# A change to a kernel

A Trainium2 kernel in raw Bass. Each change is traced through the code before it is run; then its result is given, and at the end why.

## The inputs

From the reference program:

~~~python
kernel_name = 'mk_gps_d2_gnn_r16_a4d18e'
~~~

The reference program's inputs, by name, type and shape:

~~~text
x: float32 [3125, 256]
src: int32 [50000]
dst: int32 [50000]
edge_attr_384: float32 [50000, 384]
L0_gnn_Wq: float32 [256, 256]
L0_gnn_bq: float32 [256]
L0_gnn_Wk: float32 [256, 256]
L0_gnn_bk: float32 [256]
L0_gnn_Wv: float32 [256, 256]
L0_gnn_bv: float32 [256]
L0_gnn_Wskip: float32 [256, 256]
L0_gnn_bskip: float32 [256]
L0_gnn_Wgate: float32 [1, 768]
L0_gnn_bgate: float32 [1]
L0_gnn_ln_w: float32 [256]
L0_gnn_ln_b: float32 [256]
L0_gnn_prelu_a: float32 []
L0_mix_Wqkv: float32 [256, 768]
L0_mix_Wproj: float32 [256, 256]
L0_mix_bproj: float32 [256]
L0_mix_ln_g: float32 [256]
L0_mix_ln_b: float32 [256]
L0_mix_Wg1: float32 [256, 64]
L0_mix_bg1: float32 [64]
L0_mix_Wg2: float32 [64, 256]
L0_mix_bg2: float32 [256]
L0_ffn_Wr: float32 [256, 8]
L0_ffn_br: float32 [8]
L0_ffn_W1: float32 [8, 256, 256]
L0_ffn_b1: float32 [8, 256]
L0_ffn_g1: float32 [8, 256]
L0_ffn_be1: float32 [8, 256]
L0_ffn_m1: float32 [8, 256]
L0_ffn_v1: float32 [8, 256]
L0_ffn_W2: float32 [8, 256, 256]
L0_ffn_b2: float32 [8, 256]
L0_ffn_g2: float32 [8, 256]
L0_ffn_be2: float32 [8, 256]
L0_ffn_m2: float32 [8, 256]
L0_ffn_v2: float32 [8, 256]
L0_ffn_Wo: float32 [8, 256, 256]
L0_ffn_bo: float32 [8, 256]
L1_gnn_W_edge: float32 [256, 384]
L1_gnn_b_edge: float32 [256]
L1_gnn_W_node: float32 [256, 256]
L1_gnn_b_node: float32 [256]
L1_gnn_base_weight: float32 [256, 256]
L1_gnn_spline_weight: float32 [256, 256, 7]
L1_gnn_spline_scaler: float32 [256, 256]
L1_mix_w_qkv: float32 [768, 256, 5]
L1_mix_bn_gamma: float32 [768]
L1_mix_bn_beta: float32 [768]
L1_mix_w_dw: float32 [768, 1, 5]
L1_mix_w_pw: float32 [768, 32, 1]
L1_mix_w_res: float32 [256, 512, 1]
L1_mix_b_res: float32 [256]
L1_ffn_W1: float32 [256, 1024]
L1_ffn_b1: float32 [1024]
L1_ffn_Wg: float32 [1024, 8]
L1_ffn_bg: float32 [8]
L1_ffn_Wd: float32 [8, 1024, 256]
L1_ffn_bd: float32 [8, 256]
~~~

## The kernel

This version passes the check below. Parts that the changes do not touch are left out, as marked.

~~~python
from contextlib import ExitStack
import numpy as np
import concourse.bass as bass
from concourse import mybir
from concourse.alu_op_type import AluOpType as ALU
F32 = mybir.dt.float32
I32 = mybir.dt.int32
BF16 = mybir.dt.bfloat16
ACT = mybir.ActivationFunctionType
AX = mybir.AxisListType
P = 128
N = 3125
NT = -(-N // P)
NP = NT * P
F = 256
FT = F // P
U = 5
TU = NT // U
CW = NP // 10
NC = NP // CW
E = 50000
G = 2
UN = 4
ROW_TILES = 4
ET = -(-E // P) + G
ET += -ET % ROW_TILES
EP = ET * P
# ... lines 28 to 32 left out
LINES = 64
# ... lines 34 to 39 stand in the diff
ED = 384
EC = ED // P
BIG = 1.0e30
LN_EPS = 1e-5
# ... lines 44 to 55 left out
        self.eng, self.sem, self.n, self.base = eng, sem, 0, 0
# ... lines 57 to 67 left out
        self.nc, self.name, self.ctx = nc, name, ExitStack()
# ... lines 69 to 72 left out
    def sb(self, name, shape, dt=F32):
        return self.ctx.enter_context(self.nc.sbuf_tensor(f"{self.name}_{name}", shape, dt))
    def gather_sem(self, name):
        return self.nc.alloc_semaphore(f"{self.name}_{name}")
    def sem(self, name):
        return self.ctx.enter_context(self.nc.semaphore(f"{self.name}_{name}"))
# ... lines 79 to 82 left out
        def _(sp):
            start = used[0]
            for i, n in enumerate(used):
                if i + 1 == len(used) or used[i + 1] != n + 1:
                    sp.sem_clear(range(start, n + 1))
                    start = used[i + 1] if i + 1 < len(used) else None
# ... lines 89 to 99 left out
def layer_norm(nc, name, src, rows, cols, ident, banks, spread=None):
# ... lines 101 to 105 left out
        transposed, copied, own = st.sem("transposed"), st.sem("copied"), st.sem("own")
# ... lines 107 to 127 left out
            def _(pe):
                for tt in range(TU):
                    for u in range(U):
                        pe.wait_ge(rows_ready, tt * U + u + 1)
                        pe.wait_ge(copied, (tt * U + u) * FT + FT)
                        for f in range(FT):
                            nc.tensor.transpose(banks[u][:, f * P:(f + 1) * P],
                                                rows[:, bass.ds(tt * U + u, 1), f * P:(f + 1) * P],
                                                ident[:]).then_inc(transposed, 1)
            @block.scalar
            def _(act):
                act.sem_inc(copied, U * FT)
                act.wait_ge(var_ready, 1)
                nc.scalar.activation(rstd[:], mv[:, :, 1], ACT.Sqrt).then_inc(std_ready, 1)
                with act.Fori(0, TU) as tt:
                    for u in range(U):
                        act.wait_ge(transposed, (tt * U + u) * FT + FT)
                        for f in range(FT):
                            to = cols[:, f, bass.ds((tt * U + u) * P, P)]
                            nc.scalar.activation(to, banks[u][:, f * P:(f + 1) * P], ACT.Copy).then_inc(copied, 1)
# ... lines 148 to 152 left out
        rows = st.sb("rows", [P, U, n, F])
        loaded, product, added = st.sem("loaded"), st.sem("product"), st.sem("added")
# ... lines 155 to 185 left out
            def _(dve):
                dve.sem_inc(added, U)
                with dve.Fori(0, TU) as tt:
                    for u in range(U):
                        dve.wait_ge(stored[u], (tt + 1) * (16 * n))
                        for j in range(n):
                            dve.wait_ge(product, (tt * U + u) * n + j + 1)
                            nc.vector.tensor_tensor(rows[:, u, j], bank(u * n + j), b[:, j], ALU.add).then_inc(added, 1)
def constants(nc, a, m, banks):
    R = ET // ROW_TILES
    ALL = ROW_TILES * NT
    PARTS = -(-STEPS // 512)
    with Stage(nc, "const") as st:
# ... lines 199 to 207 left out
        peak = st.sb("peak", [ALL, 2])
# ... lines 209 to 215 stand in the diff
        packed = m.xT[0:1].rearrange("p f n -> p (f n)")[:, 2 * LINE_WIDE:2 * LINE_WIDE + 1024].rearrange("p (k n) -> p k n", k=2)
        edges, nodes, filled, made = st.sem("edges"), st.sem("nodes"), st.sem("filled"), st.sem("made")
        ends_loaded, halved = st.sem("ends_loaded"), st.sem("halved")
        own, tables, turned, lines, used = (st.sem(x) for x in ("own", "tables", "turned", "lines", "used"))
        def part(j):
            return slice(j * 512, min(STEPS, (j + 1) * 512))
        with nc.Block() as block:
            @block.sync
            def _(sp):
                sp.dma_start(dst_i[:], a["dst_tiles"]).then_inc(edges, 16)
                for half in range(2):
                    sp.dma_start(lines_i[half * LINES:(half + 1) * LINES], a["dst_lines"]).then_inc(ends_loaded, 16)
                sp.dma_start(m.src[:], a["src_tiles"]).then_inc(nodes, 16)
                sp.dma_start(m.x[:], a["x"].rearrange("(t p) f -> p t f", p=P)).then_inc(nodes, 16)
                sp.wait_ge(nodes, 32)
# ... lines 231 to 262 left out
            def _(dve):
# ... lines 264 to 291 left out
                c(nc.vector.tensor_tensor_scan(ends, ones, count, 0.0, ALU.mult, ALU.add))
# ... lines 293 to 299 stand in the diff
                c(nc.vector.scalar_tensor_tensor(shift, tile_no[0:1], float(1 << PACK), shift, ALU.mult, ALU.add))
                c(nc.vector.tensor_copy(step, shift))
                c(nc.vector.tensor_tensor(step[:, 1:NT], shift[:, 1:NT], shift[:, 0:NT - 1], ALU.subtract))
# ... lines 303 to 309 stand in the diff
                    dve.wait_ge(lines, j + 1)
                    c(nc.vector.scalar_tensor_tensor(packed[:, j % 2, 0:w], number[0:1, part(j)], float(G),
# ... lines 312 to 341 left out
def step_at(eng, m, s):
    v = eng.value_load(m.steps[0:1, bass.ds(s, 1)])
    why = "the steps are made of tiles that exist"
    t = eng.snap(eng.bass.s_assert_within(v >> PACK, 0, NT - 1, skip_runtime_bounds_check_because=why))
    i = eng.snap(eng.bass.s_assert_within(v & ((1 << PACK) - 1), 0, ET - G, skip_runtime_bounds_check_because=why))
    return t, i
def word_at(eng, m, s):
    return eng.value_load(m.steps[0:1, bass.ds(s, 1)])
def node_tile(eng, v):
    return eng.snap(eng.bass.s_assert_within(v >> PACK, 0, NT - 1,
                                             skip_runtime_bounds_check_because="the steps are made of tiles that exist"))
def edge_tile(eng, v):
    return eng.snap(eng.bass.s_assert_within(v & ((1 << PACK) - 1), 0, ET - G,
# ... lines 355 to 364 stand in the diff
        ix = st.sb("ix", [P, RING * G], I32)
        in_x = NT * F // (G * 2 * F)
        qv_x = m.x[:].rearrange("p t f -> p (t f)")[:, 0:in_x * G * 2 * F].rearrange("p (u g f) -> p u g f", u=in_x, g=G)
        qv_more = st.sb("qv", [P, RING - in_x, G, 2 * F])
# ... lines 369 to 381 stand in the diff
            @block.sync
            def _(sp):
# ... lines 384 to 389 stand in the diff
                        t, i = step_at(sp, m, r * RING + u)
# ... lines 391 to 398 left out
                        sp.dma_start(m.d_v[u % UN][:, bass.ds(i, G), :], qv(u)[:, :, F:2 * F]).then_inc(stored[u], 16)
# ... lines 400 to 414 stand in the diff
                    for u in range(RING):
                        pool.wait_ge(index, r * RING + (u + 1))
# ... lines 417 to 424 left out
            def _(pe):
                pe.wait_ge(k_loaded, 16)
                def spread_out(r, u):
# ... lines 428 to 434 stand in the diff
                    t, i = step_at(pe, m, r * RING + u)
                    pe.wait_ge(hots, r * RING + (u + 1 + UN))
                    pe.wait_ge(freed, r * RING + (u + 1 + RING - UN))
                    for g in range(G):
# ... lines 439 to 465 stand in the diff
                    dve.wait_ge(k_made, r * RING + (u + 1))
                    nc.vector.tensor_scalar(hotT[:, u % UN], numbers(u), m.node[:, bass.ds(t, 1)], None, ALU.is_equal).then_inc(hots, 1)
                def score(r, u, more):
# ... lines 469 to 472 left out
                    nc.vector.tensor_tensor(qk[:, u % 2].rearrange("p (g f) -> p g f", g=G), qv(u)[:, :, 0:F],
                                            banks[u % UN][:, 0:G * F].rearrange("p (g f) -> p g f", g=G), ALU.mult).then_inc(freed, 1)
# ... lines 475 to 480 left out
                    nc.vector.tensor_reduce(dot[:, u % 2], qk[:, u % 2].rearrange("p (g h d) -> p g h d", g=G, h=HEADS),
                                            AX.X, ALU.add).then_inc(reduced, 1)
# ... lines 483 to 485 left out
                    at = m.scores[:, :, bass.ds(i, G)]
                    nc.vector.tensor_tensor(at, at, dot[:, u % 2].rearrange("p g h -> p h g"), ALU.add).then_inc(scored, 1)
                last = last_round(dve, m, RING)
                for u in range(2):
# ... lines 490 to 500 stand in the diff
    ROW = TR * P
    with Stage(nc, "largest") as st:
        dst = st.sb("dst", [R, 3, ROW], I32)
        S = st.sb("S", [R, HEADS, ROW])
        wide = st.sb("V", [P, HEADS, ROW])
        V = wide[0:R]
        W = st.sb("W", [R, HEADS, ROW])
# ... lines 508 to 515 left out
        loaded, own, rows, scans, turned, done, backs, kept = (
            st.sem(x) for x in ("loaded", "own", "rows", "scans", "turned", "done", "backs", "kept"))
        with nc.Block() as block:
            @block.sync
            def _(sp):
                for j, x in enumerate(("dst_scan", "before_scan", "after_scan")):
                    sp.dma_start(dst[:, j], a[x]).then_inc(loaded, 16)
                sp.wait_ge(loaded, 48)
# ... lines 524 to 545 left out
            def _(act):
                for b in range(TR):
                    act.wait_ge(backs, b + 1)
                    nc.scalar.activation(m.probs[:].rearrange("p (r b) h -> p b r h", b=TR)[:, b],
                                         banks[b][:, 0:HEADS * R].rearrange("p (h r) -> p r h", h=HEADS), ACT.Copy)
            @block.vector
            def _(dve):
# ... lines 553 to 568 left out
                for j, (seen, out) in enumerate(((S, V), (V, W))):
# ... lines 570 to 582 left out
                    dve.wait_ge(turned, 3 * j + 3)
# ... lines 584 to 588 left out
                dve.sem_inc(done, 1)
        unordered_scores(nc, a, m, st, S, wide)
def unordered_scores(nc, a, m, st, S, wide):
# ... lines 592 to 599 stand in the diff
    ix = st.sb("ix", [P, 1], I32)
    got = st.sb("got", [P, HEADS])
    named, kept, arrived, used, maxed, stored, own, indexed, taken, gathers = (
        st.sem(x) for x in ("named", "rows_kept", "arrived", "used", "maxed", "stored", "own2", "indexed", "taken", "gathers"))
    gathered = st.gather_sem("gathered")
    rows_begun = st.sem("rows_begun")
    with nc.Block() as block:
        @block.sync
        def _(sp):
            with sp.If(sp.value_load(m.unsorted[0:1, 0:1], min_val=0, max_val=1) > 0):
                sp.dma_start(m.d_rows, S[:].rearrange("r h e -> r (h e)")).then_inc(kept, 16)
# ... lines 611 to 617 stand in the diff
                sp.dma_start(m.d_best.rearrange("(t p) h -> p t h", p=P), best[:]).then_inc(stored, 16)
# ... lines 619 to 634 left out
        def _(dve):
            with dve.If(dve.value_load(m.unsorted[0:1, 0:1], min_val=0, max_val=1) > 0):
# ... lines 637 to 642 left out
                with dve.Fori(0, R) as r:
                    dve.wait_ge(arrived, r * 32 + 32)
                    nc.vector.tensor_copy(mask[:, 0], to[:]).then_inc(own, 1)
                    dve.wait_ge(own, r * (4 * NT + 1) + (start + 1))
                    dve.sem_inc(rows_begun, 1)
                    with dve.Fori(0, NT) as t:
                        done = r * (4 * NT + 1) + t * 4 + (start + 1)
# ... lines 650 to 656 stand in the diff
                        b = best[:, bass.ds(t, 1), :]
                        nc.vector.tensor_tensor(b, b, row_best[:].unsqueeze(1), ALU.max).then_inc(own, 1)
                        dve.wait_ge(own, done + 4)
# ... lines 660 to 662 left out
                with dve.Fori(0, ET) as j:
                    dve.wait_ge(gathered, j * 16 + 16)
                    nc.vector.tensor_copy(m.probs[:, bass.ds(j, 1), :], got[:].unsqueeze(1)).then_inc(taken, 1)
def attention_sums(nc, a, m, banks):
    WIDE = F + HEADS
    with Stage(nc, "attend") as st:
# ... lines 669 to 673 left out
        weighted, multiplied, kept, hots, copied, own = (
            st.sem(x) for x in ("weighted", "multiplied", "kept", "hots", "copied", "own"))
        diff, exps, free, x_loaded = st.sem("diff"), st.sem("exps"), st.sem("free"), st.sem("x_loaded")
        arrived = [st.sem(f"arrived{u}") for u in range(UN)]
        with nc.Block() as block:
# ... lines 679 to 691 stand in the diff
                act.wait_ge(diff, 3)
                nc.scalar.activation(m.probs[:], m.probs[:], ACT.Exp, scale=float(HD) ** -0.5).then_inc(exps, 1)
                def distance(word, u, g):
                    t, i = node_tile(act, word), edge_tile(act, word)
                    nc.scalar.activation(far[:, u, g * P:(g + 1) * P], m.node_no[:, bass.ds(t * P, P)], ACT.Abs,
                                         bias=minus[:, bass.ds(i + g, 1)]).then_inc(own, 1)
                def one_hot(r, u):
                    act.wait_ge(own, r * (UN * G) + (G * u + G))
                    act.wait_ge(multiplied, r * UN + (u + 1))
                    nc.scalar.activation(hot[:, u], far[:, u], ACT.Relu, scale=-1.0, bias=1.0).then_inc(hots, 1)
# ... lines 702 to 781 left out
            def _(pe):
                with pe.Fori(0, rounds_of(pe, m)) as r:
                    for u in range(UN):
                        s = pe.snap(r * UN + u)
                        pe.wait_ge(hots, s + (1 + UN))
                        pe.wait_ge(copied, s + 1)
                        pe.wait_ge(weighted, s + (1 + UN))
                        pe.wait_ge(kept, s + 1)
                        for g in range(G):
# ... lines 791 to 921 stand in the diff
    with Stage(nc, "mix") as st:
# ... lines 923 to 926 left out
        gate = st.sb("gate", [P, 2, CW])
        folded, wq_kept, gained, b1_made, own, own_pool = (
# ... lines 929 to 935 stand in the diff
                    nc.tensor.matmul(banks[7][:, 0:GH], m.mix_ln[:, 1, f:f + 1].to_broadcast([P, P]), m.wg1[:, f], start=f == 0, stop=f == FT - 1)
# ... lines 937 to 1038 left out
def node_layers(nc, a, m, banks):
# ... lines 1040 to 1044 left out
    with Stage(nc, "nodes") as st:
        W = st.sb("W", [P, XQ, 3, FT, F])
# ... lines 1047 to 1054 left out
        top = st.sb("top", [P, U])
        total = st.sb("total", [P, U])
# ... lines 1057 to 1073 left out
        loaded, own, std_bn, scales, x_biased, own_pool = (
            st.sem(x) for x in ("loaded", "own", "std_bn", "scales", "x_biased", "own_pool"))
        wload = [st.sem(f"wload{e}") for e in range(XQ)]
        hid, relu, outs, summed, begun = (st.sem(x) for x in ("hid", "relu", "outs", "summed", "begun"))
# ... lines 1078 to 1080 left out
        logits, zs, exps, w_ready, turned_w, kept_w, biased = (
            st.sem(x) for x in ("logits", "zs", "exps", "w_ready", "turned_w", "kept_w", "biased"))
# ... lines 1083 to 1116 left out
            def _(pool):
                for p in range(TU):
                    nc.gpsimd.tensor_tensor(m.x[:, tiles(p)], m.x[:, tiles(p)], bproj.unsqueeze(1).to_broadcast([P, U, F]), ALU.add).then_inc(x_biased, 1)
                for p in range(TU):
                    pool.wait_ge(var_a, p + 1)
                    nc.gpsimd.memset(m.sums[:, tiles(p)], 0.0)
# ... lines 1123 to 1377 left out
        ix = st.sb("ix", [P, UN * G], I32)
# ... lines 1379 to 1383 left out
        loaded, index, made, ready, multiplied, kept, biased = (
            st.sem(x) for x in ("w", "index", "made", "ready", "multiplied", "kept", "biased"))
# ... lines 1386 to 1392 left out
            def _(sp):
                sp.dma_start(w[:], a["gnn1_wedge"]).then_inc(loaded, 16)
                sp.dma_start(b[:], a["gnn1_bedge"]).then_inc(loaded, 16)
                with sp.Fori(0, rounds_of(sp, m)) as r:
                    for u in range(UN):
                        t, i = step_at(sp, m, r * UN + u)
                        sp.wait_ge(made, r * UN + (u + 1))
                        sp.sem_inc(free, 1)
                        sp.dma_start(eT[:, u], a["edges"][:, bass.ds(i, G)]).then_inc(arrived[u], 16)
            @block.scalar
            def _(act):
                with act.Fori(0, rounds_of(act, m)) as r:
                    for u in range(UN):
                        t, i = step_at(act, m, r * UN + u)
                        act.wait_ge(ready, r * UN + (u + 1))
                        nc.scalar.activation(ix[:, u * G:(u + 1) * G], m.src[:, bass.ds(i, G)], ACT.Copy).then_inc(index, 1)
# ... lines 1409 to 1466 left out
                def project(r, u):
                    pe.wait_ge(arrived[u], r * 16 + 16)
                    pe.wait_ge(biased, r * UN + u)
                    for g in range(G):
                        for c in range(EC):
                            mm = nc.tensor.matmul(banks[u][:, g * F:(g + 1) * F], eT[:, u, g, c], w[:, c], start=c == 0, stop=c == EC - 1)
                    mm.then_inc(made, 1)
# ... lines 1474 to 1497 left out
KS = 7
def spline_layer(nc, a, m, banks):
    SETS = 3
# ... lines 1501 to 1509 left out
        wide = st.sb("wide", [P, SETS, KS, FT * P])
        spl = st.sb("spl", [P, SETS, KS, FT * P])
        loaded, turned, copied, own, own_act, parts, bases, made, added, knots = (
            st.sem(x) for x in ("loaded", "turned", "copied", "own", "own_act", "parts", "bases", "made", "added", "knots"))
        with nc.Block() as block:
            @block.sync
            def _(sp):
                for to, x in ((wb, "base_w"), (ws, "spline_w"), (scaler, "spline_scaler")):
                    sp.dma_start(to[:], a[x]).then_inc(loaded, 16)
                sp.wait_ge(loaded, 48)
# ... lines 1520 to 1633 left out
        loaded, own, own_act = st.sem("loaded"), st.sem("own"), st.sem("own_act")
        (sq_done, root, lns, ln, scaled, turned, tcopied, h_made, h_kept, h_seen, var_in, var_out, tables) = (
            st.sem(x) for x in ("sq", "root", "lns", "ln", "scaled", "turned", "tcopied", "h_made", "h_kept", "h_seen",
                                "var_in", "var_out", "tables"))
# ... lines 1638 to 1646 left out
            def _(sp):
                for to, x in ((w[:], "ball_w"), (gb[:], "ball_bn"), (wdw[:], "ball_wdw"), (mix[:, :, 1], "ball_wpw"),
                              (wres[:], "ball_wres"), (bres[:], "ball_bres")):
                    sp.dma_start(to, a[x]).then_inc(loaded, 16)
                sp.wait_ge(loaded, 16 * 6)
# ... lines 1652 to 1888 left out
        before = st.sb("before", [P, P])
# ... lines 1890 to 1894 left out
        top = st.sb("top", [P, NT])
        total = st.sb("total", [P, NT])
# ... lines 1897 to 1908 left out
        rows = m.rows[:].rearrange("p t f -> p (t f)")
# ... lines 1910 to 1912 left out
        loaded, own, hid, gelu, logits, z_kept, turned_z, zs, exps, chosen, counted, placed, named, made = (
            st.sem(x) for x in ("loaded", "own", "hid", "gelu", "logits", "z_kept", "turned_z", "zs", "exps", "chosen", "counted",
                                "placed", "named", "made"))
        experts, turned, staged, x_stored = (st.sem(x) for x in ("experts", "turned", "staged", "x_stored"))
# ... lines 1917 to 2077 left out
        turned2, copied, y_made, done = (st.sem(x) for x in ("turned2", "copied", "y_made", "done"))
# ... lines 2079 to 2128 left out
            def _(act):
                for j in range(SLOTS):
                    for q in range(2):
                        act.wait_ge(turned2, 2 * j + q + 1)
                        if j >= U:
                            act.wait_ge(y_made, j - U + 1)
                        nc.scalar.activation(hS[:, j % U * HID + q * HALF:j % U * HID + (q + 1) * HALF], banks[j % 2 * 2 + q][:, 0:HALF],
                                             ACT.Copy).then_inc(copied, 1)
# ... lines 2137 to 2150 left out
def network(nc, a, out):
    ctx = ExitStack()
    with ctx:
        m = Memory()
        def sb(name, shape, dt=F32):
            return ctx.enter_context(nc.sbuf_tensor(name, shape, dt))
        m.psum = ctx.enter_context(nc.psum_tensor("bank", [P, 8 * 512], F32))
        banks = [m.psum[:, i * 512:(i + 1) * 512] for i in range(8)]
        m.out = out
        m.ident = sb("ident", [P, P])
        m.zeros = sb("zeros", [P, 512])
        m.x = sb("x", [P, NT, F])
        m.rows = sb("rows", [P, NT, F])
        m.xT = sb("xT", [P, FT, NP])
        edge_ctx = ctx.enter_context(ExitStack())
        m.sums = edge_ctx.enter_context(nc.sbuf_tensor("sums", [P, NT, F + HEADS], F32))
        step_ctx = edge_ctx.enter_context(ExitStack())
        area, m.node, m.src, m.dst, m.rounds, m.unsorted = (
            step_ctx.enter_context(nc.sbuf_tensor(name, shape, dt)) for name, shape, dt in (
# ... lines 2170 to 2173 left out
        m.node_no, m.steps = m.area[:, 0:NP], m.area[0:1, NP:NP + STEPS].bitcast(I32)
        m.wnode = m.area[:, 2 * U * F:2 * U * F + FT * F].rearrange("p (f n) -> p f n", f=FT)
        m.wskip, m.wproj = (m.area[:, NP + 3 * U * F + k * FT * F:NP + 3 * U * F + (k + 1) * FT * F].rearrange("p (f n) -> p f n", f=FT)
# ... lines 2177 to 2182 stand in the diff
        m.d_steps = nc.dram_tensor("steps_copy", (1, STEPS), I32, kind="Internal").ap()
# ... lines 2184 to 2190 left out
        with nc.sbuf_tensor("probs", [P, ET, HEADS], F32) as m.probs, nc.sbuf_tensor("scores", [P, HEADS, ET], F32) as m.scores:
# ... lines 2192 to 2194 left out
            largest_scores(nc, a, m, banks)
# ... lines 2196 to 2213 stand in the diff
        spline_layer(nc, a, m, banks)
        edge_ctx.close()
# ... lines 2216 to 2231 left out
    src = np.concatenate([f["src"], np.zeros(EP - E, np.int32)])
# ... lines 2233 to 2293 left out
~~~

## The check

Each version is built for the chip and then run in the instruction-level simulator with its race detector on. The run must end, and the outputs must be finite and agree with the reference within bounds. A version can fail by a data race, a semaphore race, a deadlock, NaN or inf, wrong values, a read of memory that it has not written, or a refusal by the build. The simulator fills memory that was never written with NaN and refuses most reads of bytes that still belong to an earlier tile.

## Change 1, to the kernel above

~~~diff
--- before.py
+++ after.py
@@ -34,6 +34,8 @@
 LINE_WIDE = (LINE + 1) * P
 assert LINES * LINE >= ET and LINES * 2 == P and NP < 1 << 16
 RING = 8
+FIRST, SHIFT, SECOND = 5, 3, NT // 2
+FEWEST = {UN: 2, RING: FIRST + SHIFT + SECOND + 2}
 STEPS = (NT * -(-ET // G) // RING + 2) * RING
 HEADS = 4
 HD = F // HEADS
@@ -209,7 +211,7 @@
         work = st.sb("work", [1, 8, NT])
         count_i = st.sb("count_i", [1, NT], I32)
         number = st.sb("number", [NT, STEPS])
-        begun = st.sb("begun", [NT, STEPS])
+        begun = m.rows[0:NT].rearrange("p t f -> p (t f)")[:, 0:STEPS]
         columns = st.sb("columns", [NT, 2])
         lines_i = m.xT[:].rearrange("p f n -> p (f n)")[:, 0:LINE_WIDE].bitcast(I32)
         lines_f = m.xT[:].rearrange("p f n -> p (f n)")[:, LINE_WIDE:2 * LINE_WIDE]
@@ -293,7 +295,7 @@
                 for k, many in enumerate((UN, RING)):
                     for j in range(2):
                         c(nc.vector.tensor_scalar(m.rounds[:, 2 * k + j:2 * k + j + 1], ends[:, NT - 1:NT],
-                                                  float(many - 1 - j * many), None, ALU.add))
+                                                  float(many - 1 - j * many), float((FEWEST[many] - j) * many), ALU.add, ALU.max))
                     c(nc.vector.tensor_scalar(m.rounds[:, 2 * k:2 * k + 2], m.rounds[:, 2 * k:2 * k + 2], many.bit_length() - 1, None, ALU.arith_shift_right))
                 c(nc.vector.tensor_tensor(begin, ends, count, ALU.subtract))
                 c(nc.vector.scalar_tensor_tensor(shift, begin, -float(G), first, ALU.mult, ALU.add))
@@ -303,7 +305,7 @@
                 dve.sem_inc(tables, 1)
                 dve.wait_ge(turned, 7)
                 c(nc.vector.tensor_copy(columns[:], banks[4][0:NT, 0:2]))
-                c(nc.vector.tensor_scalar(begun[:], number[:], columns[:, 0:1], None, ALU.is_ge))
+                c(nc.vector.tensor_scalar(begun, number[:], columns[:, 0:1], None, ALU.is_ge))
                 dve.sem_inc(tables, 1)
                 for j in range(PARTS):
                     w = min(STEPS, (j + 1) * 512) - j * 512
@@ -355,10 +357,10 @@
                                              skip_runtime_bounds_check_because="the steps are made of tiles that exist"))
 def last_round(eng, m, many=UN):
     at = 3 if many == RING else 1
-    return eng.value_load(m.rounds[0:1, at:at + 1], min_val=1, max_val=STEPS // many - 1)
+    return eng.value_load(m.rounds[0:1, at:at + 1], min_val=FEWEST[many] - 1, max_val=STEPS // many - 1)
 def rounds_of(eng, m, many=UN):
     at = 2 if many == RING else 0
-    return eng.value_load(m.rounds[0:1, at:at + 1], min_val=NT // many, max_val=STEPS // many)
+    return eng.value_load(m.rounds[0:1, at:at + 1], min_val=FEWEST[many], max_val=STEPS // many)
 def edge_scores(nc, a, m, banks):
     with Stage(nc, "scores") as st:
         k = st.sb("k", [P, NT, F])
@@ -369,13 +371,25 @@
         hotT = st.sb("hotT", [P, UN, G * P])
         qk = st.sb("qk", [P, 2, G * F])
         dot = st.sb("dot", [P, 2, G, HEADS])
+        wk, wv = (m.vec[:, 2 * k:2 * k + 2] for k in range(2))
+        x_tile = wk.rearrange("p f n -> p (f n)").rearrange("p (k f n) -> p k f n", k=2, f=FT)
+        ekv = m.vec[:, 4:8].rearrange("p (u k) f -> p u (k f)", u=2)
+        top = st.sb("top", [P, FT])
+        again = st.sb("again", [P, NT])
+        total = st.sb("total", [P, FT])
+        kT = m.rows[:].rearrange("p t f -> p (t f)").rearrange("p (f n) -> p f n", f=FT)
         freed, reduced, index, spread, hots, k_made, scored = (
             st.sem(x) for x in ("freed", "reduced", "index", "spread", "hots", "k_made", "scored"))
+        (w_loaded, product, kT_kept, shift, exps, own, spread_in, spread_root, front_made, ekv_kept, back_made) = (
+            st.sem(x) for x in ("w_loaded", "product", "kT_kept", "shift", "exps", "own", "spread_in", "spread_root",
+                                "front_made", "ekv_kept", "back_made"))
+        tiled = st.sem("tiled")
+        steps_saved = st.sem("steps_saved")
         k_loaded, gathers, seen = st.sem("k_loaded"), st.sem("gathers"), st.sem("seen")
         stored = [st.sem(f"stored{u}") for u in range(RING)]
         gathered = [st.gather_sem(f"gathered{g}") for g in range(RING * G)]
         def numbers(u):
-            return banks[UN + u % UN][:, 0:G * P]
+            return banks[UN + u % 2][:, 0:G * P]
         def qv(u):
             return qv_x[:, u] if u < in_x else qv_more[:, u - in_x]
         with nc.Block() as block:
@@ -384,6 +398,9 @@
                 for u in range(RING):
                     sp.sem_inc(stored[u], 16)
                 sp.dma_start(k[:], m.d_k.rearrange("(t p) f -> p t f", p=P)).then_inc(k_loaded, 16)
+                sp.dma_start(wk, a["mix_wk"]).then_inc(w_loaded, 16)
+                sp.dma_start(wv, a["mix_wv"]).then_inc(w_loaded, 16)
+                sp.dma_start(m.d_steps, m.steps).then_inc(steps_saved, 16)
                 rounds = rounds_of(sp, m, RING)
                 with sp.Fori(0, rounds) as r:
                     for u in range(RING):
@@ -400,15 +417,57 @@
                 for u in range(RING):
                     sp.wait_ge(stored[u], rounds * 16 + 16)
                     sp.sem_inc(seen, 1)
+                sp.wait_ge(steps_saved, 16)
             @block.scalar
             def _(act):
                 act.sem_inc(freed, RING)
-                with act.Fori(0, rounds_of(act, m, RING)) as r:
+                act.sem_inc(kT_kept, FT)
+                act.sem_inc(ekv_kept, 1)
+                def sources(r, u):
+                    s = act.snap(r * RING + u)
+                    t, i = step_at(act, m, s)
+                    act.wait_ge(freed, s + 1)
+                    nc.scalar.activation(ix[:, u * G:(u + 1) * G], m.src[:, bass.ds(i, G)], ACT.Copy).then_inc(index, 1)
+                def take_tile(t):
+                    act.wait_ge(front_made, t + 1)
+                    nc.scalar.activation(x_tile[:, 0], kT[:, :, bass.ds(t * P, P)], ACT.Copy).then_inc(tiled, 1)
+                    nc.scalar.activation(x_tile[:, 1], m.xT[:, :, bass.ds(t * P, P)], ACT.Copy).then_inc(tiled, 1)
+                def keep_front(t, u):
+                    act.wait_ge(front_made, t + 2)
+                    act.wait_ge(back_made, t + 1)
+                    nc.scalar.activation(ekv[:, u], banks[6][:], ACT.Copy).then_inc(ekv_kept, 1)
+                for u in range(RING):
+                    sources(0, u)
+                with act.Fori(0, FIRST) as n:
                     for u in range(RING):
-                        s = act.snap(r * RING + u)
-                        t, i = step_at(act, m, s)
-                        act.wait_ge(freed, s + 1)
-                        nc.scalar.activation(ix[:, u * G:(u + 1) * G], m.src[:, bass.ds(i, G)], ACT.Copy).then_inc(index, 1)
+                        sources(n + 1, u)
+                        if u % 2:
+                            j = u // 2
+                            act.wait_ge(product, n * 4 + (j + 1))
+                            nc.scalar.activation(kT[:, j % 2, bass.ds((n * 2 + j // 2) * CW, CW)], banks[6 + j % 2][:, 0:CW], ACT.Copy).then_inc(kT_kept, 1)
+                with act.Fori(FIRST + 1, FIRST + SHIFT) as r:
+                    for u in range(RING):
+                        sources(r, u)
+                for c in range(FT):
+                    act.wait_ge(shift, c + 1)
+                    nc.scalar.activation(kT[:, c, 0:N], kT[:, c, 0:N], ACT.Exp, bias=top[:, c:c + 1],
+                                         accum_out=total[:, c:c + 1]).then_inc(exps, 1)
+                for u in range(RING):
+                    sources(FIRST + SHIFT, u)
+                with act.Fori(0, SECOND) as n:
+                    for u in range(RING):
+                        sources(n + (FIRST + SHIFT + 1), u)
+                        if u in (0, 4):
+                            take_tile(n * 2 + u // 4)
+                        if u in (2, 6):
+                            keep_front(n * 2 + u // 4, u // 4)
+                with act.Fori(FIRST + SHIFT + SECOND + 1, rounds_of(act, m, RING)) as r:
+                    for u in range(RING):
+                        sources(r, u)
+                take_tile(NT - 1)
+                keep_front(NT - 1, 0)
+                act.wait_ge(spread_in, 1)
+                nc.scalar.activation(m.twice[:], m.twice[:], ACT.Sqrt).then_inc(spread_root, 1)
             @block.gpsimd
             def _(pool):
                 with pool.Fori(0, rounds_of(pool, m, RING)) as r:
@@ -428,7 +487,7 @@
                     t, i = step_at(pe, m, r * RING + u)
                     line = pe.snap(i >> LINE_BITS)
                     at = pe.snap((i & (LINE - 1)) * P)
-                    pe.wait_ge(hots, r * RING + (u + 1))
+                    pe.wait_ge(hots, r * RING + (u + 1 + UN - 2))
                     nc.tensor.matmul(numbers(u), m.pick[:, bass.ds(line, 1)].to_broadcast([P, P]),
                                      m.lines[:, bass.ds(at, G * P)], start=True, stop=True).then_inc(spread, 1)
                 def keys(r, u):
@@ -439,27 +498,77 @@
                         mm = nc.tensor.matmul(banks[u % UN][:, g * F:(g + 1) * F], hotT[:, u % UN, g * P:(g + 1) * P],
                                               k[:, bass.ds(t, 1), :].rearrange("p t f -> p (t f)"), start=True, stop=True)
                     mm.then_inc(k_made, 1)
+                def project(n, j):
+                    pe.wait_ge(w_loaded, 32)
+                    pe.wait_ge(kT_kept, n * 4 + (j + 1))
+                    for f in range(FT):
+                        mm = nc.tensor.matmul(banks[6 + j % 2][:, 0:CW], wk[:, f, j % 2 * P:(j % 2 + 1) * P],
+                                              m.xT[:, f, bass.ds((n * 2 + j // 2) * CW, CW)], start=f == 0, stop=f == FT - 1)
+                    mm.then_inc(product, 1)
+                def front(t):
+                    pe.wait_ge(tiled, 2 * t + 2)
+                    pe.wait_ge(ekv_kept, t + 1)
+                    for c in range(FT):
+                        nc.tensor.transpose(banks[6][:, c * P:(c + 1) * P], x_tile[:, 0, c], m.ident[:])
+                    for f in range(FT):
+                        mm = nc.tensor.matmul(banks[6][:, F:2 * F], x_tile[:, 1, f], wv[:, f], start=f == 0, stop=f == FT - 1)
+                    mm.then_inc(front_made, 1)
+                def back(t, u):
+                    pe.wait_ge(ekv_kept, t + 2)
+                    for c in range(FT):
+                        mm = nc.tensor.matmul(banks[7][:, c * P:(c + 1) * P], ekv[:, u, c * P:(c + 1) * P],
+                                              ekv[:, u, F + c * P:F + (c + 1) * P], start=False, stop=False)
+                    mm.then_inc(back_made, 1)
+                def step(r, u):
+                    if u + UN - 1 < RING:
+                        spread_out(r, u + UN - 1)
+                    else:
+                        spread_out(r + 1, u + UN - 1 - RING)
+                    keys(r, u)
                 last = last_round(pe, m, RING)
                 for u in range(UN - 1):
                     spread_out(0, u)
-                with pe.Fori(0, last) as r:
+                with pe.Fori(0, FIRST) as r:
                     for u in range(RING):
-                        if u + UN - 1 < RING:
-                            spread_out(r, u + UN - 1)
-                        else:
-                            spread_out(r + 1, u + UN - 1 - RING)
-                        keys(r, u)
+                        step(r, u)
+                        if u % 2:
+                            project(r, u // 2)
+                with pe.Fori(FIRST, FIRST + SHIFT) as r:
+                    for u in range(RING):
+                        step(r, u)
+                pe.wait_ge(kT_kept, 2 + 4 * FIRST)
+                nc.tensor.matmul(banks[7][:, 0:F], m.zeros[:, 0:P], m.zeros[:, 0:F], start=True, stop=False)
+                with pe.Fori(0, SECOND) as n:
+                    for u in range(RING):
+                        step(n + (FIRST + SHIFT), u)
+                        if u in (1, 5):
+                            front(n * 2 + u // 4)
+                        if u in (4, 7):
+                            back(n * 2 + u // 7, u // 7)
+                with pe.Fori(FIRST + SHIFT + SECOND, last) as r:
+                    for u in range(RING):
+                        step(r, u)
+                front(NT - 1)
                 for u in range(RING):
                     if u + UN - 1 < RING:
                         spread_out(last, u + UN - 1)
                     keys(last, u)
+                back(NT - 1, 0)
+                nc.tensor.matmul(banks[7][:, 0:F], m.zeros[:, 0:P], m.zeros[:, 0:F], start=False, stop=True).then_inc(back_made, 1)
             @block.vector
             def _(dve):
                 dve.sem_inc(hots, UN)
                 dve.sem_inc(k_made, UN)
                 dve.sem_inc(reduced, 2)
                 dve.sem_inc(scored, 1)
+                dve.sem_inc(back_made, 2)
+                dve.sem_inc(front_made, 1)
                 nc.vector.memset(m.scores[:], 0.0).then_inc(scored, 1)
+                c_ = Chain(dve, own)
+                c_(nc.vector.memset(m.context[:], 0.0))
+                c_(nc.vector.reciprocal(again[:], m.twice[:]))
+                c_(nc.vector.scalar_tensor_tensor(m.twice[:], m.twice[:], -LN_EPS, again[:], ALU.add, ALU.mult))
+                nc.vector.tensor_scalar(m.twice[:], m.twice[:], LN_EPS, None, ALU.add).then_inc(spread_in, 1)
                 def one_hot(r, u):
                     t, i = step_at(dve, m, r * RING + u)
                     dve.wait_ge(spread, r * RING + (u + 1))
@@ -490,11 +599,27 @@
                     t, i = step_at(dve, m, u)
                     dve.wait_ge(spread, u + 1)
                     nc.vector.tensor_scalar(hotT[:, u % UN], numbers(u), m.node[:, bass.ds(t, 1)], None, ALU.is_equal).then_inc(hots, 1)
-                with dve.Fori(0, last) as r:
+                with dve.Fori(0, FIRST + 1) as r:
+                    for u in range(RING):
+                        score(r, u, True)
+                dve.wait_ge(kT_kept, 2 + 4 * FIRST)
+                for c in range(FT):
+                    nc.vector.tensor_reduce(top[:, c:c + 1], kT[:, c, 0:N], AX.X, ALU.max, negate=True).then_inc(shift, 1)
+                with dve.Fori(FIRST + 1, last) as r:
                     for u in range(RING):
                         score(r, u, True)
                 for u in range(RING):
                     score(last, u, False)
+                B = HD // 2
+                dve.wait_ge(exps, FT)
+                c_(nc.vector.reciprocal(total[:], total[:]))
+                dve.wait_ge(spread_root, 1)
+                c_(nc.vector.reciprocal(m.twice[:], m.twice[:]))
+                dve.wait_ge(back_made, 2 + NT + 1)
+                for c in range(FT):
+                    for b in range(P // B):
+                        at = slice(b * B, (b + 1) * B)
+                        nc.vector.tensor_scalar(m.context[at, c, at], banks[7][at, c * P + b * B:c * P + (b + 1) * B], total[at, c:c + 1], None, ALU.mult)
 def largest_scores(nc, a, m, banks):
     TR = ROW_TILES
     R = ET // TR
@@ -592,8 +717,8 @@
     R, _, ROW = S.shape
     node_of = st.sb("node_of", [P, NT])
     to = st.sb("to", [P, ROW], I32)
-    mask = st.sb("mask", [P, 2, ROW])
-    row = st.sb("row", [P, HEADS, ROW])
+    mask = m.x[:].rearrange("p t f -> p (t f)")[:, 0:2 * ROW].rearrange("p (k n) -> p k n", k=2)
+    row = m.x[:].rearrange("p t f -> p (t f)")[:, 2 * ROW:(2 + HEADS) * ROW].rearrange("p (h n) -> p h n", h=HEADS)
     best = st.sb("best", [P, NT, HEADS])
     row_best = st.sb("row_best", [P, HEADS])
     index = st.sb("index", [P, ET], I32)
@@ -611,7 +736,7 @@
                 sp.wait_ge(kept, 16)
                 with sp.Fori(0, R) as r:
                     sp.wait_ge(used, r + 1)
-                    sp.dma_start(row[:].rearrange("p h e -> p (h e)"),
+                    sp.dma_start(row.rearrange("p h e -> p (h e)"),
                                  m.d_rows[bass.ds(r, 1), :].to_broadcast([P, HEADS * ROW])).then_inc(arrived, 16)
                     sp.dma_start(to[:], a["dst_scan"][bass.ds(r, 1), :].to_broadcast([P, ROW])).then_inc(arrived, 16)
                 sp.wait_ge(maxed, 1)
@@ -650,7 +775,7 @@
                         nc.vector.tensor_scalar(mask[:, 1], mask[:, 0], node_of[:, bass.ds(t, 1)], -BIG,
                                                 ALU.not_equal, ALU.mult).then_inc(own, 1)
                         dve.wait_ge(own, done + 1)
-                        nc.vector.tensor_tensor(wide[:], row[:], mask[:, 1].unsqueeze(1).to_broadcast([P, HEADS, ROW]), ALU.add).then_inc(own, 1)
+                        nc.vector.tensor_tensor(wide[:], row, mask[:, 1].unsqueeze(1).to_broadcast([P, HEADS, ROW]), ALU.add).then_inc(own, 1)
                         dve.wait_ge(own, done + 2)
                         nc.vector.tensor_reduce(row_best[:], wide[:], AX.X, ALU.max).then_inc(own, 1)
                         dve.wait_ge(own, done + 3)
@@ -679,13 +804,21 @@
             @block.sync
             def _(sp):
                 sp.dma_start(m.x[:], a["x"].rearrange("(t p) f -> p t f", p=P)).then_inc(x_loaded, 16)
+                for to, x in ((m.wqT, "mix_wqT"), (m.wg1, "mix_wg1"), (m.wg2, "mix_wg2"), (m.bg1, "mix_bg1"), (m.bg2, "mix_bg2"), (m.mix_ln, "mix_ln")):
+                    sp.dma_start(to[:], a[x]).then_inc(x_loaded, 16)
+                for j, x in enumerate(("gnn_bskip", "gnn_ln_w", "gnn_ln_b", "mix_bproj")):
+                    sp.dma_start(m.vec[:, j], a[x]).then_inc(x_loaded, 16)
+                sp.dma_start(m.vec[:, 4:7], a["gnn_wgate"]).then_inc(x_loaded, 16)
+                sp.dma_start(m.vec[:, 7], a["gnn1_bnode"]).then_inc(x_loaded, 16)
+                sp.dma_start(m.bgate[:], a["gnn_bgate"]).then_inc(x_loaded, 16)
+                sp.dma_start(m.slope[:], a["gnn_slope"]).then_inc(x_loaded, 16)
                 with sp.Fori(0, rounds_of(sp, m)) as r:
                     for u in range(UN):
                         t, i = step_at(sp, m, r * UN + u)
                         sp.wait_ge(weighted, r * UN + (u + 1))
                         sp.sem_inc(free, 1)
                         sp.dma_start(v[:, u], m.d_v[u][:, bass.ds(i, G), :]).then_inc(arrived[u], 16)
-                sp.wait_ge(x_loaded, 16)
+                sp.wait_ge(x_loaded, 16 * 15)
             @block.scalar
             def _(act):
                 act.sem_inc(multiplied, UN)
@@ -791,131 +924,6 @@
                             mm = nc.tensor.matmul(banks[u][:, 0:WIDE], hot[:, u, g * P:(g + 1) * P], pv[:, u, g],
                                                   start=g == 0, stop=g == G - 1)
                         mm.then_inc(multiplied, 1)
-def linear_attention(nc, a, m, banks):
-    B = 32
-    with Stage(nc, "context") as st:
-        wk = st.sb("wk", [P, FT, F])
-        wv = st.sb("wv", [P, FT, F])
-        ek = st.sb("ek", [P, 2, F])
-        v = st.sb("v", [P, 2, F])
-        top = st.sb("top", [P, FT])
-        again = st.sb("again", [P, NT])
-        total = st.sb("total", [P, FT])
-        kT = m.rows[:].rearrange("p t f -> p (t f)").rearrange("p (f n) -> p f n", f=FT)
-        loaded, product, copied, shift, exps, own = (st.sem(x) for x in ("loaded", "product", "copied", "shift", "exps", "own"))
-        saved, later, spread_in, spread_out = (st.sem(x) for x in ("saved", "later", "spread_in", "spread_out"))
-        turned, v_made, ek_copied, v_copied, done = (st.sem(x) for x in ("turned", "v_made", "ek_copied", "v_copied", "done"))
-        with nc.Block() as block:
-            @block.sync
-            def _(sp):
-                sp.dma_start(wk[:], a["mix_wk"]).then_inc(loaded, 16)
-                sp.dma_start(wv[:], a["mix_wv"]).then_inc(loaded, 16)
-                sp.dma_start(m.d_steps, m.steps).then_inc(saved, 16)
-                for to, x in ((m.wqT, "mix_wqT"), (m.wg1, "mix_wg1"), (m.wg2, "mix_wg2"), (m.bg1, "mix_bg1"), (m.bg2, "mix_bg2"), (m.mix_ln, "mix_ln")):
-                    sp.dma_start(to[:], a[x]).then_inc(later, 16)
-                for j, x in enumerate(("gnn_bskip", "gnn_ln_w", "gnn_ln_b", "mix_bproj")):
-                    sp.dma_start(m.vec[:, j], a[x]).then_inc(later, 16)
-                sp.dma_start(m.vec[:, 4:7], a["gnn_wgate"]).then_inc(later, 16)
-                sp.dma_start(m.vec[:, 7], a["gnn1_bnode"]).then_inc(later, 16)
-                sp.dma_start(m.bgate[:], a["gnn_bgate"]).then_inc(later, 16)
-                sp.dma_start(m.slope[:], a["gnn_slope"]).then_inc(later, 16)
-                sp.wait_ge(saved, 16)
-                for to, x in ((m.wskip, "gnn_wskip"), (m.wproj, "mix_wproj"), (m.wnode, "gnn1_wnode")):
-                    sp.dma_start(to, a[x]).then_inc(later, 16)
-                sp.wait_ge(loaded, 32)
-                sp.wait_ge(later, 16 * 17)
-            @block.tensor
-            def _(pe):
-                pe.wait_ge(loaded, 32)
-                with pe.Fori(0, NC) as i:
-                    for c in range(FT):
-                        pe.wait_ge(copied, i * FT + c + 1)
-                        for f in range(FT):
-                            mm = nc.tensor.matmul(banks[c][:, 0:CW], wk[:, f, c * P:(c + 1) * P],
-                                                  m.xT[:, f, bass.ds(i * CW, CW)], start=f == 0, stop=f == FT - 1)
-                        mm.then_inc(product, 1)
-                pe.wait_ge(exps, FT)
-                for c in range(FT):
-                    nc.tensor.matmul(banks[6 + c][:, 0:P], m.zeros[:, 0:P], m.zeros[:, 0:P], start=True, stop=False)
-                def front(t, u):
-                    pe.wait_ge(ek_copied, t + 1)
-                    for c in range(FT):
-                        tr = nc.tensor.transpose(banks[u][:, c * P:(c + 1) * P], kT[:, c, bass.ds(t * P, P)], m.ident[:])
-                    tr.then_inc(turned, 1)
-                    pe.wait_ge(v_copied, t + 1)
-                    for f in range(FT):
-                        mm = nc.tensor.matmul(banks[2 + u][:, 0:F], m.xT[:, f, bass.ds(t * P, P)], wv[:, f],
-                                              start=f == 0, stop=f == FT - 1)
-                    mm.then_inc(v_made, 1)
-                def back(t, u):
-                    pe.wait_ge(ek_copied, t + 3)
-                    pe.wait_ge(v_copied, t + 3)
-                    for c in range(FT):
-                        mm = nc.tensor.matmul(banks[6 + c][:, 0:P], ek[:, u, c * P:(c + 1) * P], v[:, u, c * P:(c + 1) * P],
-                                              start=False, stop=False)
-                    mm.then_inc(done, 1)
-                front(0, 0)
-                for tt in range(NT // 2):
-                    front(tt * 2 + 1, 1)
-                    back(tt * 2, 0)
-                    front(tt * 2 + 2, 0)
-                    back(tt * 2 + 1, 1)
-                back(NT - 1, 0)
-                for c in range(FT):
-                    nc.tensor.matmul(banks[6 + c][:, 0:P], m.zeros[:, 0:P], m.zeros[:, 0:P], start=False, stop=True).then_inc(done, 1)
-            @block.scalar
-            def _(act):
-                act.sem_inc(copied, FT)
-                act.wait_ge(spread_in, 1)
-                nc.scalar.activation(m.twice[:], m.twice[:], ACT.Sqrt).then_inc(spread_out, 1)
-                with act.Fori(0, NC) as i:
-                    for c in range(FT):
-                        act.wait_ge(product, i * FT + c + 1)
-                        nc.scalar.activation(kT[:, c, bass.ds(i * CW, CW)], banks[c][:, 0:CW], ACT.Copy).then_inc(copied, 1)
-                act.wait_ge(shift, FT)
-                for c in range(FT):
-                    nc.scalar.activation(kT[:, c, 0:N], kT[:, c, 0:N], ACT.Exp, bias=top[:, c:c + 1],
-                                         accum_out=total[:, c:c + 1]).then_inc(exps, 1)
-                act.sem_inc(ek_copied, 2)
-                with act.Fori(0, NT // 2) as half:
-                    t = half * 2
-                    for u in range(2):
-                        act.wait_ge(turned, t + u + 1)
-                        act.wait_ge(done, t + u + 1)
-                        nc.scalar.activation(ek[:, u], banks[u][:, 0:F], ACT.Copy).then_inc(ek_copied, 1)
-                act.wait_ge(turned, NT)
-                act.wait_ge(done, NT)
-                nc.scalar.activation(ek[:, 0], banks[0][:, 0:F], ACT.Copy).then_inc(ek_copied, 1)
-            @block.vector
-            def _(dve):
-                c_ = Chain(dve, own)
-                dve.sem_inc(v_copied, 2)
-                dve.sem_inc(done, 2)
-                c_(nc.vector.memset(m.context[:], 0.0))
-                c_(nc.vector.reciprocal(again[:], m.twice[:]))
-                c_(nc.vector.scalar_tensor_tensor(m.twice[:], m.twice[:], -LN_EPS, again[:], ALU.add, ALU.mult))
-                nc.vector.tensor_scalar(m.twice[:], m.twice[:], LN_EPS, None, ALU.add).then_inc(spread_in, 1)
-                dve.wait_ge(copied, FT * NC + FT)
-                for c in range(FT):
-                    nc.vector.tensor_reduce(top[:, c:c + 1], kT[:, c, 0:N], AX.X, ALU.max, negate=True).then_inc(shift, 1)
-                with dve.Fori(0, NT // 2) as half:
-                    t = half * 2
-                    for u in range(2):
-                        dve.wait_ge(v_made, t + u + 1)
-                        dve.wait_ge(done, t + u + 1)
-                        nc.vector.tensor_copy(v[:, u], banks[2 + u][:, 0:F]).then_inc(v_copied, 1)
-                dve.wait_ge(v_made, NT)
-                dve.wait_ge(done, NT)
-                nc.vector.tensor_copy(v[:, 0], banks[2][:, 0:F]).then_inc(v_copied, 1)
-                dve.wait_ge(exps, FT)
-                c_(nc.vector.reciprocal(total[:], total[:]))
-                dve.wait_ge(spread_out, 1)
-                c_(nc.vector.reciprocal(m.twice[:], m.twice[:]))
-                dve.wait_ge(done, 2 + NT + FT)
-                for c in range(FT):
-                    for b in range(P // B):
-                        at = slice(b * B, (b + 1) * B)
-                        nc.vector.tensor_scalar(m.context[at, c, at], banks[6 + c][at, at], total[at, c:c + 1], None, ALU.mult)
 def gated_mix(nc, a, m, banks):
     GH = F // 4
     CH = U * P
@@ -929,7 +937,13 @@
             st.sem(x) for x in ("folded", "wq_kept", "gained", "b1_made", "own", "own_pool"))
         hidden, scaled, gelu, turned, hT_kept, gated, sig, made, mixed = (
             st.sem(x) for x in ("hidden", "scaled", "gelu", "turned", "hT_kept", "gated", "sig", "made", "mixed"))
+        later = st.sem("later")
         with nc.Block() as block:
+            @block.sync
+            def _(sp):
+                for to, x in ((m.wskip, "gnn_wskip"), (m.wproj, "mix_wproj"), (m.wnode, "gnn1_wnode")):
+                    sp.dma_start(to, a[x]).then_inc(later, 16)
+                sp.wait_ge(later, 16 * 3)
             @block.tensor
             def _(pe):
                 for f in range(FT):
@@ -2177,6 +2191,15 @@
                             for k in range(2))
         m.mixed = m.rows[:].rearrange("p t f -> p (t f)").rearrange("p (c f n) -> p c f n", c=TU, f=FT)
         m.twice = step_ctx.enter_context(nc.sbuf_tensor("twice", [P, NT], F32))
+        GH = F // 4
+        vec_ctx = ctx.enter_context(ExitStack())
+        m.vec, m.bgate, m.slope = (vec_ctx.enter_context(nc.sbuf_tensor(name, shape, F32)) for name, shape in (
+            ("vec", [P, 8, F]), ("bgate", [P, 1]), ("slope", [P, 1])))
+        mix_ctx = ctx.enter_context(ExitStack())
+        m.wqT, m.wg1, m.wg2, m.bg1, m.bg2, m.mix_ln, m.context = (
+            mix_ctx.enter_context(nc.sbuf_tensor(name, shape, F32)) for name, shape in (
+                ("wqT", [P, FT, F]), ("wg1", [P, FT, GH]), ("wg2", [GH, F]), ("bg1", [P, GH]), ("bg2", [P, FT]),
+                ("mix_ln", [P, 2, FT]), ("context", [P, FT, P])))
         line_ctx = ctx.enter_context(ExitStack())
         m.pick = line_ctx.enter_context(nc.sbuf_tensor("pick", [P, LINES], BF16))
         m.lines = line_ctx.enter_context(nc.sbuf_tensor("lines", [P, LINE_WIDE], BF16))
@@ -2196,18 +2219,10 @@
             attention_sums(nc, a, m, banks)
         line_ctx.close()
         recycle_semaphores(nc)
-        GH = F // 4
-        with ExitStack() as vec_ctx:
-            m.vec, m.bgate, m.slope = (vec_ctx.enter_context(nc.sbuf_tensor(name, shape, F32)) for name, shape in (
-                ("vec", [P, 8, F]), ("bgate", [P, 1]), ("slope", [P, 1])))
-            with ExitStack() as mix_ctx:
-                m.wqT, m.wg1, m.wg2, m.bg1, m.bg2, m.mix_ln, m.context = (
-                    mix_ctx.enter_context(nc.sbuf_tensor(name, shape, F32)) for name, shape in (
-                        ("wqT", [P, FT, F]), ("wg1", [P, FT, GH]), ("wg2", [GH, F]), ("bg1", [P, GH]), ("bg2", [P, FT]),
-                        ("mix_ln", [P, 2, FT]), ("context", [P, FT, P])))
-                linear_attention(nc, a, m, banks)
-                gated_mix(nc, a, m, banks)
-            node_layers(nc, a, m, banks)
+        gated_mix(nc, a, m, banks)
+        mix_ctx.close()
+        node_layers(nc, a, m, banks)
+        vec_ctx.close()
         recycle_semaphores(nc)
         edge_convolution(nc, a, m, banks)
         step_ctx.close()
~~~

### Trace

1. The hunks in order.
   - New constants FIRST, SHIFT, SECOND and FEWEST.
   - `begun` moves into `m.rows`.
   - The round counts get a floor, and the bounds of `last_round` and `rounds_of` change.
   - `edge_scores` takes over `linear_attention`: `wk`, `wv`, `x_tile` and `ekv` in `m.vec`, `kT` in `m.rows`, `numbers` on banks 4 and 5, banks 6 and 7 for the new work, thirteen new semaphores.
   - `mask` and `row` move into `m.x`.
   - `attention_sums` loads the weights, and `gated_mix` loads three more.
   - `m.vec` and the mix tensors are allocated earlier.

2. Shapes. NT=25, NP=3200, CW=320, ET=396, so STEPS=(25*198//8+2)*8=4960. `begun` needs 4960 of 6400 columns. FEWEST[8]=5+3+12+2=22. `m.rounds` becomes max(ends+7, 176)>>3 ≥ 22 and max(ends-1, 168)>>3 ≥ 21, consistent with the new `min_val`. With UN the floors are 2 and 1. The ADD then MAX pair has two immediates, and the shift stays a separate instruction.

3. Do all engines cover every round? ACT runs 0, then 1..5, 6..7, 8, 9..20, 21..rounds-1. PE runs 0..4, 5..7, 8..19, 20..last-1, last. DVE runs 0..5, 6..last-1, last. The floor of 22 keeps the fixed loops inside the range.

4. `numbers(u)` has two banks. For step s, `spread_out` waits `hots` ≥ s+3. DVE starts it at 4, and one_hot(s-2) brings it to s+3, so the previous reader of the bank is finished. Does this earlier demand block? Step s issues spread_out(s+3), which needs one_hot(s+1). The prologue supplies 0 and 1, and `score` keeps one_hot two ahead. In the PE prologue, spread_out(2) needs 5, which one_hot(0) gives. No cycle shows.

5. Projection k=4n+j uses bank 6+j%2. `kT_kept` starts at 2 and the wait is k+1, so copy k-2 is complete. Chunks are 2n+j//2, from 0 to 9, each for both c. ACT waits `product` ≥ k+1. At k=19 the kept count ends at 22 = 2+4*FIRST, which both DVE and PE await. sources(5,7) before the last copy needs score(4,7), whose keys precede project(4,3). Nothing waits on itself.

6. DVE reduces after round 5. ACT sources(6,u) need only round 5, while sources(7,u) need round 6, which follows the reductions. The reductions need only copies already queued before them. Exp c waits `shift` ≥ c+1, so `top` is written and the in-place update cannot pass the reduction.

7. `x_tile` overlays `wk`. take_tile(0) waits `front_made` ≥ 1, met by the pre-increment. Could PE still read `wk`? ACT has already waited `product` ≥ 20, so every projection is complete.

8. Does take_tile(0) read `kT` before Exp has landed? ACT never waits on `exps`. After Exp come sources(8,0..7), then sources(9,0), which waits `freed` ≥ 73. That is score 64, which consumes a gather whose index was written by sources(8,0), an ACT instruction after both Exps. The Trainium skill's PSUM page calls the ScalarE queue strict FIFO and says engine-attached increments fire on completion. Through index, gather, score and `freed`, the pipeline is therefore flushed past Exp. This ordering is indirect but present.

9. Second phase, tile t. front(t) waits `tiled` ≥ 2t+2 and `ekv_kept` ≥ t+1, which means keep_front(t-1) has read bank 6. take_tile(t) needs front(t-1). keep_front(t) waits `front_made` ≥ t+2, exactly front(t), and `back_made` ≥ t+1, meaning back(t-2) has released the slot. back(t) waits `ekv_kept` ≥ t+2, exactly keep_front(t). Tile 0 has thresholds 2, 1, 2, 1, 2; tile 12 has 26, 13, 14, 13, 14; tile 24 has 50, 25, 26, 25, 26.

10. Interleaving at n: take_tile(2n) follows sources(n+9,0), needing score(n+8,0), whose keys precede front at u=1. keep_front at u=2 needs score(n+8,2), and PE reaches back only at u=4. Odd tiles use 4, 5, 6, 7: score(n+8,6) is possible before back at 7. For tile 24, ACT needs scores through round last-1, all of whose keys precede front(24). No deadlock.

11. PSUM groups. The Trainium skill's PSUM page says `first_mm` clears a whole bank for the quadrants written. Bank 7 gets one zero matmul over columns 0:256 with start=True, after `kT_kept` ≥ 22, and both c products only accumulate. Bank 6's start in columns 256:512 leaves transpose data intact, and nothing later accumulates onto 0:256. The final count is 2+25+1=28, the DVE wait. The context extraction uses c*P+b*B with B=32, matching the former blocks.

12. Tail columns 3125..3199 of `kT` are copied without Exp, as an unnormalised product of `m.xT` padding; the V product uses the same padding. The computation is unchanged from the removed function. The call that fills `m.xT` and the first writer of `m.twice` are in omitted lines.

13. SBUF at `edge_scores`, assuming area is NP+STEPS words:
    - ident, zeros and the three large tensors: 79360.
    - sums 26000, area 32640, node, src, dst, rounds and unsorted about 3288, twice 100: 141388.
    - vec, bgate, slope 8200, mix tensors 4888, lines 2432, probs and scores 12672: 169580.
    - k 25600, ix 64, qv 8192, hotT 4096, qk 4096, dot 64, top, again and total 116: 211808.

    The limit is 212992, leaving about 1.1 KB before small padding. It fits, narrowly. The context exits remain nested: lines, mix, vec, step, sums.

14. `mask` and `row` take 3072 of `m.x`'s 6400 columns. The `qv` stores are awaited at the end of `edge_scores`, and `m.x` is reloaded in the attend stage. That stage's count is 1+6+4+1+1+1+1=15, matching `16 * 15`. The steps copy is awaited, and the three area weights load only in the mix stage, after attention has used the steps; three completions give 48. Whether omitted mix lines read those weights is not printed; their names point to node_layers.

15. `m.context` is zeroed in a chain before its blocks are written, and stays allocated until `gated_mix` ends. `m.twice` goes DVE, ACT via `spread_in`, DVE via `spread_root`. `act.snap` now also receives plain integers; no printed line shows a refusal.

16. No printed line yields a fault. The riskiest access is take_tile(0) reading `kT` after Exp, closed by `act.wait_ge(freed, s + 1)` in sources(9,0). The narrow space total is the second risk. The forecast is a pass.

Verdict before the run: it passes the check (chance of passing: 80 in 100).

### Result

The version passed the check. It also gave the right result on a Trainium2 chip.

## Why change 1 passed

A near version deadlocked:

~~~text
DeadlockException: Deadlock detected!
simulate(): machine quiescent with 13 timeline(s) still parked — deadlock:
  Core 0: ACT waits for DVE, DVE waits for PE, PE waits for ACT.
  The program has branches, so an instruction said to be still to come may never run.
  Core 0: ACT is stuck at I-2192 (RegisterAlu, just before kernel.py:430): scores_freed (Sem125) is 77 and must be >= 78. DVE I-4887 (TensorTensor, kernel.py:582) adds 1 on each pass of its loop, and DVE is stuck in that loop at I-5100; 15 more instructions would add to it.
[cut]
~~~

From that version to this one:

~~~diff
--- before.py
+++ after.py
@@ -545,5 +545,5 @@
                             front(n * 2 + u // 4)
                         if u in (4, 7):
-                            back(n * 2 + u // 4, u // 4)
+                            back(n * 2 + u // 7, u // 7)
                 with pe.Fori(FIRST + SHIFT + SECOND, last) as r:
                     for u in range(RING):
~~~

The change most easily breaks where ACT, PE and DVE wait on one another in the second phase. PE runs `step(n + (FIRST + SHIFT), u)` and then, at u=4, `back(n * 2 + u // 7, u // 7)`. For n=0 that is `back(0, 0)`, which waits `ekv_kept` ≥ 2. `keep_front(0, 0)` supplies it after `sources(9, 2)`, which needs only score 66, whose keys PE has already issued. `back(1, 1)` comes at u=7, after `front(1)` at u=5.

The near version wrote `u // 4`, so both calls became `back(1, 1)`, and the call at u=4 waited for `ekv_kept` ≥ 3. Only `keep_front(1, 1)` gives that. It stands after `sources(9, 6)` on ACT and also needs `front(1)`, which is later on PE.

The message fits n=0. `scores_freed` 77 is 8 initial increments plus scores 0 to 68. ACT needs 78 in `sources(9, 5)`, where s=77, so it needs score 69. The keys of step 69 are PE's u=5 work, behind the blocked `back`. DVE waits for PE, and PE waits for ACT. The message does not print PE's semaphore; `ekv_kept` is inferred from the code.

The deciding rule comes from the code: on an in-order engine, a wait must not depend on work queued behind it through another engine's wait.

The trace in hindsight. The forecast was right. Steps 9 and 10 decided it: the thresholds of tile 0 and the placement of `front` and `back` at u=1, 4, 5 and 7 show that each `back` follows what feeds it. The near run confirms that the interleaving in step 10 was the fragile part. Step 8 depends on the left-out gather and score lines. Step 13 assumes the size of area and about 3288 bytes for small tensors. Steps 12 and 14 leave some writers or readers in left-out lines. The pass settles the doubts over space in step 13 and over `act.snap` with plain integers in step 15, since the build accepted both.

To carry over. When work is interleaved into a loop shared by several in-order engines, evaluate the index expression for every listed u and check that each wait is fed by instructions that do not depend on work behind that wait.
